# A change to a kernel

A Trainium2 kernel in raw Bass. Each change is traced through the code before it is run; then its result is given, and at the end why.

## The inputs

From the reference program:

~~~python
kernel_name = 'mk_decoder_preln_d2_seqx_r8_85d0f6'
~~~

The reference program's inputs, by name, type and shape:

~~~text
x: float32 [4, 256, 256]
ctx_512: float32 [4, 256, 64]
mask_SxS2_bk1: bool [256, 256]
mask_BxS2_bf0: bool [4, 256]
L0_attn_Wq: float32 [3, 256, 256]
L0_attn_Wk: float32 [3, 256, 256]
L0_attn_Wv: float32 [3, 256, 256]
L0_attn_fc_w: float32 [256, 256]
L0_attn_fc_b: float32 [256]
L0_xattn_W_k: float32 [64, 64]
L0_xattn_b_k: float32 [64]
L0_xattn_ln_gamma: float32 [256]
L0_xattn_ln_beta: float32 [256]
L0_ffn_W_up: float32 [16, 448, 256]
L0_ffn_W_gate: float32 [16, 448, 256]
L0_ffn_W_down: float32 [16, 256, 448]
L0_ffn_gate_inp: float32 [16, 256]
L1_attn_Wq: float32 [256, 256]
L1_attn_Wk: float32 [256, 256]
L1_attn_Wv: float32 [256, 256]
L1_attn_Wb: float32 [256, 16]
L1_attn_bb: float32 [16]
L1_attn_Wo: float32 [256, 256]
L1_xattn_Wq: float32 [64, 64]
L1_xattn_bq: float32 [64]
L1_xattn_Wk: float32 [64, 64]
L1_xattn_bk: float32 [64]
L1_ffn_gate_w: float32 [256, 64]
L1_ffn_gate_proj: float32 [64, 256, 96]
L1_ffn_up_proj: float32 [64, 256, 96]
L1_ffn_down_proj: float32 [64, 96, 256]
~~~

## The kernel

This version passes the check below. Parts that the changes do not touch are left out, as marked.

~~~python
from contextlib import ExitStack
import numpy as np
import concourse.bass as bass
from concourse import mybir
F32 = mybir.dt.float32
F32R = mybir.dt.float32r
BF16 = mybir.dt.bfloat16
F16 = mybir.dt.float16
I32 = mybir.dt.int32
U8 = mybir.dt.uint8
ALU = mybir.AluOpType
ACT = mybir.ActivationFunctionType
AX = mybir.AxisListType
P = 128
B, S, C = 4, 256, 256
TOKENS = B * S
TILES = TOKENS // P
TPB = S // P
KC = C // P
# ... lines 20 to 46 left out
    def link(instruction):
        count[0] += 1
        instruction.then_inc(semaphore, 1)
        engine.wait_ge(semaphore, count[0])
# ... lines 51 to 55 left out
        link(dve.scalar_tensor_tensor(out=t, in0=out, scalar=-0.5, in1=out, op0=ALU.mult, op1=ALU.mult))
        link(dve.tensor_tensor(t, t, v, ALU.mult))
        link(dve.scalar_tensor_tensor(out=out, in0=t, scalar=1.5, in1=out, op0=ALU.add, op1=ALU.mult))
def split_matmul(pe, out, stationary, moving, start, stop):
    for n, (a, b) in enumerate(PASSES):
        last = pe.matmul(out, stationary[a], moving[b], start=start and n == 0, stop=stop and n == 2,
                         skip_group_check=True)
    return last
def prologue(nc, k, io, norm):
    sem = lambda name: stage_semaphore(nc, k, name)
    with ExitStack() as own:
        tmp = lambda name, shape, dt: own.enter_context(nc.sbuf_tensor(name, shape, dt))
# ... lines 68 to 79 left out
        KVT, KV, QX, KX, M_, G_ = range(6)
# ... lines 81 to 83 left out
        with nc.Block() as block:
# ... lines 85 to 103 left out
            def _(pe):
                pe.wait_ge(loaded_ctx, 16 * 7)
                pe.wait_ge(ones_set, 1)
                for n, (kind, i) in enumerate(jobs):
# ... lines 108 to 123 left out
                    else:
                        for e in range(KC):
                            for d in range(KC):
                                left = (wq if kind == M_ else wv)[:, i, d, e * P:(e + 1) * P]
                                right = wk[:, i, d, :] if kind == M_ else fct[:, d, :]
# ... lines 129 to 167 left out
def norm_tensors(nc, k, scope):
    k.norms += 1
    k.xn = scope.enter_context(nc.sbuf_tensor(f"xn_{k.norms}", [P, TILES, C], F32))
    k.xt = [scope.enter_context(nc.sbuf_tensor(f"xt{s}_{k.norms}", [P, KC, TOKENS], F32R)) for s in range(2)]
class LayerNorm:
    def __init__(self, nc, k, name):
        sem = lambda what: stage_semaphore(nc, k, f"{name}_{what}")
# ... lines 175 to 180 left out
        link = make_link(dve, self.step)
# ... lines 182 to 217 left out
        sem = lambda what: stage_semaphore(nc, k, f"{name}_{what}")
# ... lines 219 to 272 left out
    sem = lambda what: stage_semaphore(nc, k, f"a0_{what}")
    with ExitStack() as own:
        tmp = lambda name, shape, dt: own.enter_context(nc.sbuf_tensor(name, shape, dt))
# ... lines 276 to 414 left out
    sem = lambda what: stage_semaphore(nc, k, f"x0_{what}")
    with ExitStack() as own:
        tmp = lambda name, shape, dt: own.enter_context(nc.sbuf_tensor(name, shape, dt))
# ... lines 418 to 514 left out
        last = dve.max(r.top8[:, t, :], logits[:, t, 0:width])
# ... lines 516 to 523 left out
        last = dve.match_replace(chosen[:, t, :], r.top8[:, t, :], logits[:, t, :], -r.least)
# ... lines 525 to 535 left out
PAIRS = E0 // 2
# ... lines 537 to 545 left out
SLOTS = P
# ... lines 547 to 549 left out
ROW = C + E0
# ... lines 551 to 556 left out
class Experts0Tables:
    def __init__(self, nc, k, io, own):
        sem = lambda what: stage_semaphore(nc, k, f"e0_{what}")
        tmp = lambda name, shape, dt: own.enter_context(nc.sbuf_tensor(f"e0_{name}", shape, dt))
# ... lines 561 to 563 left out
        self.before = tmp("before", [P, P], BF16)
        self.ones = tmp("ones", [P, P], BF16)
        self.steps = tmp("steps", [P, TILES], F32)
# ... lines 567 to 577 left out
        self.rows = nc.dram_tensor("e0_rows", (TOKENS + SLOTS, ROW), F32, kind="Internal").ap()
        self.total = nc.dram_tensor("e0_total", (TOKENS + SLOTS, C), F32, kind="Internal").ap()
        self.gate_in, self.gate_split, self.routed = sem("gate_in"), sem("gate_split"), sem("routed")
        self.const_set, self.rows_out, self.total_out = sem("const_set"), sem("rows_out"), sem("total_out")
# ... lines 582 to 585 left out
    def fetch(self, sp, e):
        pair, j, ring = e // 2, e % 2, e % W0RING
        weights_in = self.weights_in[ring]
        for m in range(2):
            whole = self.sources[m][pair].rearrange("p (k n) -> p k n", k=KC)
            to = self.w[:, ring, m * KC * H0:(m + 1) * KC * H0].rearrange("p (k n) -> p k n", k=KC)
            full, rest = H0T * P * j, 2 * H0T * P + H0R * j
            sp.dma_start(to[:, :, 0:H0T * P], whole[:, :, full:full + H0T * P]).then_inc(weights_in, 16)
            sp.dma_start(to[:, :, H0T * P:H0], whole[:, :, rest:rest + H0R]).then_inc(weights_in, 16)
        down, at = self.sources[2][pair], 2 * KC * H0
        sp.dma_start(self.w[:, ring, at:at + H0T * C], down[:, H0T * C * j:H0T * C * (j + 1)]).then_inc(weights_in, 16)
        sp.dma_start(self.w[0:H0R, ring, at + H0T * C:], down[H0R * j:H0R * (j + 1), 2 * H0T * C:]).then_inc(weights_in, 16)
    def prepare(self, pool):
        const_set = self.const_set
        split_gate(pool, self, E0)
        pool.memset(self.before[:], 1.0).then_inc(const_set, 1)
        pool.memset(self.ones[:], 1.0).then_inc(const_set, 1)
        pool.memset(self.upto[:], 1.0).then_inc(const_set, 1)
        pool.memset(self.tokens[:], 1.0).then_inc(const_set, 1)
        pool.memset(self.past[:, :, 0:1], 1.0).then_inc(const_set, 1)
        pool.memset(self.zero[:], 0.0).then_inc(const_set, 1)
        pool.iota(self.steps[:], [[P, TILES]], base=0, channel_multiplier=0,
                  allow_small_or_imprecise_dtypes=True).then_inc(const_set, 1)
        pool.iota(self.index[:], [[1, BLOCKS0_PAD]], base=0, channel_multiplier=0,
                  allow_small_or_imprecise_dtypes=True).then_inc(const_set, 1)
        pool.iota(self.lanes[:], [[1, SLOTS]], base=0, channel_multiplier=0,
                  allow_small_or_imprecise_dtypes=True).then_inc(const_set, 1)
        pool.iota(self.lane_back[:], [[0, 1]], base=0, channel_multiplier=-1,
                  allow_small_or_imprecise_dtypes=True).then_inc(const_set, 1)
# ... lines 615 to 620 stand in the diff
                           pattern=[[1, E0], [-1, E0]], channel_multiplier=0).then_inc(const_set, 1)
        pool.iota(self.tokens[:, :, 0], [[P, TILES]], base=-TOKENS, channel_multiplier=1,
# ... lines 623 to 629 stand in the diff
        sp.wait_ge(norm.normed, TILES)
        sp.dma_start(self.rows[0:TOKENS, 0:C].rearrange("(t p) c -> p t c", p=P), k.xn[:]).then_inc(self.rows_out, 16)
        sp.wait_ge(self.rows_out, 16 * 2)
        sp.wait_ge(self.total_out, 16 * 2)
def experts0(nc, k, io, tables):
    sem = lambda what: stage_semaphore(nc, k, f"e0_{what}")
    with ExitStack() as own:
        tmp = lambda name, shape, dt: own.enter_context(nc.sbuf_tensor(f"e0_{name}", shape, dt))
# ... lines 638 to 678 left out
        with nc.Block() as block:
# ... lines 680 to 832 left out
            def _(dve):
# ... lines 834 to 850 left out
                link(dve.tensor_tensor(wt[:], ex[:], chosen[:], ALU.mult))
                link(dve.tensor_reduce(wsum[:], wt[:], AX.X, ALU.add))
                link(dve.reciprocal(wsum[:], wsum[:]))
# ... lines 854 to 860 stand in the diff
                                       ALU.is_gt))
                link(dve.tensor_reduce(needed[:], over[:], AX.X, ALU.add))
                link(dve.tensor_tensor(summand[:], needed[:].rearrange("p (o e) -> p o e", o=1).broadcast_to([P, E0, E0]),
                                       tables.upto[:], ALU.mult))
                link(dve.tensor_reduce(ends[:], summand[:], AX.X, ALU.add))
                link(dve.tensor_tensor(tables.past[:, :, 1:E0 + 1],
                                       tables.index[:].rearrange("p (b o) -> p b o", o=1).broadcast_to([P, BLOCKS0_PAD, E0]),
                                       ends[:].rearrange("p (o e) -> p o e", o=1).broadcast_to([P, BLOCKS0_PAD, E0]),
# ... lines 869 to 880 left out
                def places(b):
                    some = slice(b, b + CHUNK0)
# ... lines 883 to 897 left out
                def name(b):
# ... lines 899 to 902 left out
                    dve.tensor_tensor(ids[:, b:b + 1], id_back[:, 0:1], tables.lane_spare[:], ALU.add).then_inc(id_set, 1)
# ... lines 904 to 925 left out
HN, HD = 16, 16
BLOCK = 32
# ... lines 928 to 934 stand in the diff
    sem = lambda what: stage_semaphore(nc, k, f"a1_{what}")
    with ExitStack() as own:
        tmp = lambda name, shape, dt: own.enter_context(nc.sbuf_tensor(f"a1_{name}", shape, dt))
# ... lines 938 to 948 stand in the diff
        step, pads, slot_high, slot_done = sem("step"), sem("pads"), sem("slot_high"), sem("slot_done")
        a_turned, scored, maxed, exped = sem("a_turned"), sem("scored"), sem("maxed"), sem("exped")
        a_out = sem("a_out")
        e_turned, et_out, s_ready, s_turn, s_out = (sem("e_turned"), sem("et_out"), sem("s_ready"), sem("s_turn"),
                                                    sem("s_out"))
# ... lines 954 to 960 stand in the diff
            sem("added"))
# ... lines 962 to 964 left out
        not_first = tmp("not_first", [P, TPB], F32)
        inv_pad = tmp("inv", [P, BLOCK + 1, BLOCK], F32)
        inv = inv_pad[:, 0:BLOCK, :]
        with ExitStack() as first:
            norm_tensors(nc, k, first)
            ft = lambda name, shape, dt: first.enter_context(nc.sbuf_tensor(f"a1_{name}", shape, dt))
            w32 = ft("w32", [P, KC, NW + VB], F32)
            w = [ft(f"w{s}", [P, KC, NW + VB], F32R) for s in range(2)]
            tables = ft("tables", [P, TPB, 2, HD], F32)
# ... lines 974 to 976 left out
            def fetch(sp, norm):
# ... lines 978 to 982 left out
                sp.dma_start(tables[:], io["rope"].rearrange("(t p) a d -> p t a d", p=P)).then_inc(w_in, 16)
                sp.dma_start(bb[:], io["a1_bb"].rearrange("(a n) -> a n", a=1).broadcast_to([P, HN])).then_inc(w_in, 16)
                sp.dma_start(wo[:], io["a1_wo"].rearrange("(k p) n -> p k n", p=P)).then_inc(w_in, 16)
            def prepare(pool):
                pool.memset(identb[:], 0.0).then_inc(const_set, 1)
                pool.memset(mask[KK][:], 0.0).then_inc(const_set, 1)
                pool.memset(mask[QK][:], 0.0).then_inc(const_set, 1)
                pool.memset(not_first[:], 1.0).then_inc(const_set, 1)
                pool.memset(inv, 0.0).then_inc(const_set, 1)
                pool.wait_ge(const_set, 5)
                pool.affine_select(out=identb[:], in_=identb[:], compare_op=ALU.not_equal, fill=1.0, base=0,
                                   pattern=[[-1, P]], channel_multiplier=1).then_inc(const_set, 1)
                for kind, op in ((KK, ALU.is_gt), (QK, ALU.is_ge)):
                    pool.affine_select(out=mask[kind][:], in_=mask[kind][:], compare_op=op, fill=MASKED, base=0,
                                       pattern=[[-1, P]], channel_multiplier=1).then_inc(const_set, 1)
                pool.affine_select(out=not_first[:], in_=not_first[:], compare_op=ALU.is_gt, fill=0.0, base=0,
                                   pattern=[[P, TPB]], channel_multiplier=1).then_inc(const_set, 1)
                pool.affine_select(out=inv, in_=inv, compare_op=ALU.not_equal, fill=1.0, base=0,
                                   pattern=[[1, BLOCK], [-1, BLOCK]], channel_multiplier=0).then_inc(const_set, 1)
                pool.wait_ge(w_in, 16 * 7)
                pool.tensor_tensor(w[0][:], w32[:], k.one[:].rearrange("p (a c) -> p a c", a=1)
                                   .broadcast_to([P, KC, NW + VB]), ALU.mult).then_inc(w_split, 1)
                pool.wait_ge(w_split, 1)
                pool.tensor_tensor(w[1][:], w32[:], w[0][:].bitcast(F32), ALU.subtract).then_inc(w_split, 1)
            layernorm(nc, k, "ln3", fetch, prepare)
            with nc.Block() as block:
# ... lines 1009 to 1028 left out
                def _(act):
                    for t in range(TILES):
# ... lines 1031 to 1033 left out
                        act.activation(beta[:, t, :], k.ps[:, 2 * (t % 4) + 1, HN * HD:VB], ACT.Copy).then_inc(v_out, 1)
                @block.vector
                def _(dve):
# ... lines 1037 to 1047 left out
                    dve.tensor_tensor(beta[:], beta[:], bb[:].rearrange("p (a h) -> p a h", a=1).broadcast_to([P, TILES, HN]),
# ... lines 1049 to 1053 left out
        rden = tmp("rden", [P, HN, TPB], F32)
        srow = tmp("srow", [P, B, HN, TPB], F32)
# ... lines 1056 to 1080 stand in the diff
        STEPS = [("D", r, r + 1) for r in range(1, HB)]
        STEPS += [("W", 0, 3), ("W", 3, 6), ("W", 6, 9), ("W", 9, 13), ("W", 13, 16)]
        STEPS += [("Y", 0, 6), ("Y", 6, 10), ("Y", 10, 13), ("Y", 13, 16)]
# ... lines 1084 to 1091 stand in the diff
            @block.gpsimd
            def _(pool):
                pool.memset(slots[:, :, :, 3 * HD:SLOT], 0.0).then_inc(pads, 1)
                pool.memset(u[:], 0.0).then_inc(u_zeroed, 1)
                def slots_low(b, t, type_):
                    pool.wait_ge(slot_high, 3 * (TPB * b + t) + type_ + 1)
                    at = 1 if type_ == RK else 2
                    pool.tensor_tensor(slots[:, type_, :, at * HD:(at + 1) * HD], qk[:, TPB * b + t, min(type_, 1), :, :],
                                       slots[:, type_, :, 0:HD], ALU.subtract).then_inc(slot_done, 1)
                def diagonal(b, n):
                    at, kind, head = pair_of(b, n)
                    pool.wait_ge(exped, at + 1)
                    if n == 0 and b >= 1:
                        pool.wait_ge(de_out, 16 * 4 * b)
                    for q in range(P // BLOCK):
# ... lines 1107 to 1113 stand in the diff
                        if b == 0:
                            slots_low(0, 0, type_)
# ... lines 1116 to 1119 left out
                    pool.wait_ge(blk_in, 16 * (b + 1))
                    pool.wait_ge(s_in, 16 * (b + 1))
                    pool.tensor_tensor(blk, blk, s_blk[:].rearrange("p (r o) -> p r o", o=1).broadcast_to([P, BLOCK, BLOCK]),
                                       ALU.mult).then_inc(scaled, 1)
                    if b + 1 < B:
                        for type_ in range(3):
# ... lines 1126 to 1155 stand in the diff
                    t, type_, part = f // 6, f // 2 % 3, f % 2
                    if f < 2:
                        if b >= 1:
                            pe.wait_ge(et_out, 2 * PAIRS1 * b)
                    else:
                        pe.wait_ge(a_out, 12 * b + f - 1)
                    pe.wait_ge(slot_done, 3 * (TPB * b + t) + type_ + 1)
                    for g in range(4):
                        last = pe.transpose(k.ps[:, 4 + f % 2, g * P:(g + 1) * P],
                                            slots[:, type_, :, :].rearrange("p h s -> p (h s)")
                                            [:, (4 * part + g) * P:(4 * part + g + 1) * P], k.ident[:])
                    last.then_inc(a_turned, 1)
                def scores(b, n):
                    at, kind, head = pair_of(b, n)
# ... lines 1170 to 1174 left out
                    for i in range(2):
                        g, rows = (head + i) // 2, slice(SLOT * i, SLOT * i + 3 * HD)
                        bank = k.ps[:, 2 * (at % 2) + i, :]
                        pe.matmul(bank[:, 0:P], left[rows, g, 0:P], lt[RK][rows, g, 0:P], start=True, stop=False,
                                  skip_group_check=True)
                        pe.matmul(bank[:, P:E1COLS], left[rows, g, P:S], lt[RK][rows, g, 0:S], start=False, stop=False,
                                  skip_group_check=True)
                    for i in range(2):
                        bank = k.ps[:, 2 * (at % 2) + i, :]
                        for col in (0, 2 * P):
                            last = pe.matmul(bank[:, col:col + P], identb[:], mask[kind][:], start=False, stop=True,
                                             skip_group_check=True)
                    last.then_inc(scored, 1)
                def turn_e(b, n):
                    at, kind, head = pair_of(b, n)
                    pe.wait_ge(exped, at + 1)
                    for i in range(2):
# ... lines 1192 to 1196 left out
                        for g in range(3):
                            last = pe.transpose(k.ps[:, 4 + i, g * P:(g + 1) * P],
                                                e[:, at % 2, i, g * P:(g + 1) * P], k.ident[:])
                        last.then_inc(e_turned, 1)
                def turn_s(b):
# ... lines 1202 to 1253 stand in the diff
                        pe.wait_ge(u_out, 16 * (b + 1))
                        pe.wait_ge(et_out, 2 * PAIRS1 * (b + 1))
                        if b + 1 < B:
                            pe.wait_ge(s_out, b + 2)
                    a = et[QK][b % 2]
                    for h in heads:
                        rows = slice(2 * HD * (h % 8 // 2), 2 * HD * (h % 8 // 2 + 1))
# ... lines 1261 to 1281 left out
                pe.wait_ge(const_set, 10)
                for it in range(B + 2):
                    front, back, done = it, it - 1, it - 2
# ... lines 1285 to 1287 left out
                    for n in range(PAIRS1):
                        row = SOLVE[n] if 0 <= back < B and n in SOLVE else -1
                        if done >= 0 and n == PROJECT:
                            project(done)
                        if front < B:
                            scores(front, n)
# ... lines 1294 to 1307 stand in the diff
                        if done >= 0 and n in ATTEND:
                            attend(done, ATTEND[n])
# ... lines 1310 to 1316 left out
            def _(act):
                def slots_high(b, t, type_):
# ... lines 1319 to 1322 left out
                    act.activation(out.bitcast(F32R), qk[:, TPB * b + t, min(type_, 1), :, :]
                                   .rearrange("p h (a d) -> p h a d", a=1).broadcast_to([P, HN, 2, HD]),
                                   ACT.Copy).then_inc(slot_high, 1)
                def exps(b, n):
                    at, kind, head = pair_of(b, n)
# ... lines 1328 to 1333 left out
                    for i in range(2):
                        bank = k.ps[:, 2 * (at % 2) + i, :]
                        for t, cols in ((0, slice(0, P)), (1, slice(P, E1COLS))):
                            last = act.activation(e[:, at % 2, i, cols], bank[:, cols], ACT.Exp,
                                                  bias=nmax[:, kind, head + i, t:t + 1],
                                                  accum_out=den[:, kind, b % 2, head + i, t:t + 1])
                    last.then_inc(exped, 1)
# ... lines 1341 to 1349 stand in the diff
                           .then_inc(et_out, 1)
                def out_slots(b, f):
# ... lines 1352 to 1355 left out
                    act.activation(lt[type_][:, 4 * part:4 * part + 4, t * P:(t + 1) * P],
# ... lines 1357 to 1367 stand in the diff
                    front, done = it, it - 2
# ... lines 1369 to 1373 left out
                    for n in range(PAIRS1):
                        if done >= 0 and n == OUT_DEN:
                            act.wait_ge(den_turned, done + 1)
# ... lines 1377 to 1384 stand in the diff
                            out_e(front, n - 1)
# ... lines 1386 to 1388 left out
                        if n == 10:
# ... lines 1390 to 1392 left out
                            act.activation(s_turned[:], k.ps[0:HN * TPB, 7, 0:P], ACT.Copy).then_inc(s_out, 1)
                    if front < B:
                        out_e(front, PAIRS1 - 1)
            @block.vector
# ... lines 1397 to 1402 stand in the diff
                    pair = k.ps[:, 2 * (at % 2):2 * (at % 2) + 2, :]
                    for t, cols in ((0, slice(0, P)), (1, slice(P, E1COLS))):
                        dve.tensor_reduce(nmax[:, kind, head:head + 2, t], pair[:, :, cols], AX.X, ALU.max, negate=True)\
                           .then_inc(maxed, 1)
                def factors(b):
                    dve.wait_ge(exped, PAIRS1 * b + HN // 2)
                    link(dve.reciprocal(rden[:], den[:, KK, b % 2, :, :]))
# ... lines 1410 to 1417 stand in the diff
                wt = prod[:, W_AT:W_AT + HB * HB].rearrange("p (c j) -> p c j", c=HB)
                def invert(b, steps):
                    for kind, a, z in steps:
# ... lines 1421 to 1425 left out
                        if kind == "D":
                            terms = prod[:, 0:2 * a * a].rearrange("p (g c j) -> p g c j", g=2, c=a)
                            left = inv_d[:, :, 0:a, 0:a]
                            right = l_d[:, :, a:a + 1, 0:a].broadcast_to([P, 2, a, a])
                            to, negate = inv_d[:, :, 0:a, a], True
                        elif kind == "W":
                            terms = prod[:, 0:n * HB * (HB - a)].rearrange("p (c j k) -> p c j k", c=n, j=HB)
                            left = inv[:, a:z, a:HB].rearrange("p c (o k) -> p c o k", o=1).broadcast_to([P, n, HB, HB - a])
                            right = blk[:, HB:BLOCK, a:HB].rearrange("p (o j) k -> p o j k", o=1)\
                                .broadcast_to([P, n, HB, HB - a])
                            to, negate = wt[:, a:z, :], False
                        else:
                            terms = prod[:, 0:HB * n * z].rearrange("p (c i j) -> p c i j", c=HB, i=n)
                            left = wt[:, :, 0:z].rearrange("p c (o j) -> p c o j", o=1).broadcast_to([P, HB, n, z])
                            right = inv[:, HB:HB + z, HB + a:HB + z].rearrange("p (o j) i -> p o i j", o=1)\
                                .broadcast_to([P, HB, n, z])
                            to, negate = inv[:, 0:HB, HB + a:HB + z], True
                        link(dve.tensor_tensor(terms, left, right, ALU.mult))
                        last = dve.tensor_reduce(to, terms, AX.X, ALU.add, negate=negate)
                        if (kind, z) == ("Y", HB):
                            last.then_inc(inverted, 1)
# ... lines 1447 to 1477 stand in the diff
                        dve.wait_ge(wo_product, b)
                    for t in range(TPB):
                        last = dve.tensor_copy(
                            ot[:, :, t * P:(t + 1) * P].rearrange("p c (h d) -> p c h d", h=8),
                            rden[:, :, t:t + 1].rearrange("p (c h) o -> p c h o", c=KC).broadcast_to([P, KC, 8, HD]))
                    last.then_inc(den_ready, 1)
                def weigh_o(b):
# ... lines 1485 to 1487 left out
                    dve.tensor_tensor(flat, k.ps[:, 7, :], flat, ALU.mult).then_inc(o_ready, 1)
# ... lines 1489 to 1492 left out
                for it in range(B + 2):
                    front, back, done = it, it - 1, it - 2
                    if 0 <= back < B:
                        invert(back, IN_TURNS)
                    for n in range(PAIRS1):
                        if 0 <= back < B and n - 1 in SOLVE:
                            for part in parts(back):
# ... lines 1500 to 1509 stand in the diff
                            invert_den(done)
# ... lines 1511 to 1520 left out
def cross1(nc, k, io, weights):
    sem = lambda what: stage_semaphore(nc, k, f"x1_{what}")
    with ExitStack() as own:
        tmp = lambda name, shape, dt: own.enter_context(nc.sbuf_tensor(f"x1_{name}", shape, dt))
# ... lines 1525 to 1540 left out
        def prepare(pool):
            weights.clear_spread(pool)
            pool.wait_ge(mask_cast, 2)
            for b in range(B):
                pool.tensor_tensor(masked[:, TPB * b:TPB * (b + 1), :], query_32[:],
                                   key_32[:, b:b + 1, :].broadcast_to([P, TPB, S]), ALU.add).then_inc(mask_set, 1)
        def convert(act):
            act.wait_ge(mask_in, 32)
            act.activation(query_32[:], query_mask[:], ACT.Copy).then_inc(mask_cast, 1)
            act.activation(key_32[:], key_mask[:], ACT.Copy).then_inc(mask_cast, 1)
# ... lines 1551 to 1585 left out
        sem = lambda what: stage_semaphore(nc, k, f"e1_{what}")
        tmp = lambda name, shape, dt: own.enter_context(nc.sbuf_tensor(f"e1_{name}", shape, dt))
# ... lines 1588 to 1621 left out
    sem = lambda what: stage_semaphore(nc, k, f"e1_{what}")
    with ExitStack() as own:
        tmp = lambda name, shape, dt: own.enter_context(nc.sbuf_tensor(f"e1_{name}", shape, dt))
# ... lines 1625 to 1761 left out
        k.ps = ctx.enter_context(nc.psum_tensor("ps", [P, 8, 512], F32))
        k.x = sb("x", [P, TILES, C], F32)
        k.ident = sb("ident", [P, P], F32)
# ... lines 1765 to 1800 left out
def expert_pairs(w, down=False):
    pairs = w.reshape(PAIRS, 2, H0, C)
    rows = np.concatenate([pairs[:, 0, 0:384], pairs[:, 1, 0:384], pairs[:, 0, 384:], pairs[:, 1, 384:]], axis=1)
# ... lines 1804 to 1809 left out
def rope_tables():
# ... lines 1811 to 1814 left out
    tables = np.stack([np.concatenate([cos, cos], 1), np.concatenate([-sin, sin], 1)], axis=1)
# ... lines 1816 to 1839 left out
def kernel(**inputs):
# ... lines 1841 to 1844 left out
    io = {
        name: nc.dram_tensor(f"in_{name}", a.shape, mybir.dt.from_np(a.dtype), kind="ExternalInput").ap()
# ... lines 1847 to 1851 left out
~~~

## The check

Each version is built for the chip and then run in the instruction-level simulator with its race detector on. The run must end, and the outputs must be finite and agree with the reference within bounds. A version can fail by a data race, a semaphore race, a deadlock, NaN or inf, wrong values, a read of memory that it has not written, or a refusal by the build. The simulator fills memory that was never written with NaN and refuses most reads of bytes that still belong to an earlier tile. The race detector takes semaphore waits and drains, with what follows from them, as order. Queue order serves between TensorE's matmuls and transposes, except in the row-tile case below; on another engine it does not order a compute instruction's write after an earlier compute instruction's read, whatever the distance. It also counts as data races, when nothing orders them, two engines on one PSUM bank and 32-partition quadrant, reads included; two matmuls from different row tiles of one tiling mode into one bank and quadrant; and two Pool instructions in which different Q7 cores both read or both write the same 16 partitions, the cores being counted from each operand's start partition. A wait on an engine's compute instruction covers its earlier compute instructions. Most reads of SBUF or PSUM bytes last written under another tensor's name are refused, padding included.

## Change 1, to the kernel above

~~~diff
--- before.py
+++ after.py
@@ -615,6 +615,7 @@
         pool.iota(self.lane_spare[:], [[0, 1]], base=TOKENS, channel_multiplier=1,
                   allow_small_or_imprecise_dtypes=True).then_inc(const_set, 1)
         pool.wait_ge(const_set, 11)
+        pool.memset(self.steps[:, 0:1], -1.0).then_inc(const_set, 1)
         pool.affine_select(out=self.before[:], in_=self.before[:], compare_op=ALU.is_gt, fill=0.0, base=0,
                            pattern=[[1, P]], channel_multiplier=-1).then_inc(const_set, 1)
         pool.affine_select(out=self.upto[:], in_=self.upto[:], compare_op=ALU.is_ge, fill=0.0, base=0,
@@ -623,7 +624,7 @@
                   allow_small_or_imprecise_dtypes=True).then_inc(const_set, 1)
     def write_rows(self, sp, norm):
         k = self.k
-        sp.wait_ge(self.const_set, 14)
+        sp.wait_ge(self.const_set, 15)
         sp.dma_start(self.rows[TOKENS:TOKENS + SLOTS, :], self.zero[:]).then_inc(self.rows_out, 16)
         sp.dma_start(self.total[TOKENS:TOKENS + SLOTS, :], self.zero[:, 0:C]).then_inc(self.total_out, 16)
         sp.dma_start(self.total[0:TOKENS, :].rearrange("(t p) c -> p t c", p=P), k.x[:]).then_inc(self.total_out, 16)
@@ -854,7 +855,7 @@
                 dve.tensor_tensor(wt[:], wt[:], wsum[:].rearrange("p (t a) -> p t a", a=1).broadcast_to([P, TILES, E0]),
                                   ALU.mult).then_inc(w_ready, 1)
                 dve.wait_ge(ranked, 1)
-                dve.wait_ge(tables.const_set, 14)
+                dve.wait_ge(tables.const_set, 15)
                 counts = k.ps[:, 7, TILES * E0:(TILES + 1) * E0].rearrange("p (e o) -> p e o", o=1)
                 link(dve.tensor_tensor(over[:], counts.broadcast_to([P, E0, TILES]),
                                        tables.steps[:].rearrange("p (o s) -> p o s", o=1).broadcast_to([P, E0, TILES]),
@@ -928,7 +929,9 @@
 SLOT = 64
 GROUPS = HN * SLOT // P
 E1COLS = P + S
+U_AT = E1COLS
 MASKED = -1e30
+BLOCKS1 = S // BLOCK
 LQ, LK, RK = range(3)
 KK, QK = range(2)
 def attention1(nc, k, io):
@@ -938,11 +941,12 @@
         NW = 2 * HN * HD
         VB = HN * HD + HN
         qk = tmp("qk", [P, TILES, 2, HN, HD], F32)
-        v = tmp("v", [P, TILES, HN, HD], F32)
+        et_last = tmp("et11", [P, HN, E1COLS], F32)
+        v = et_last[:].rearrange("p h c -> p (h c)")[:, 0:TILES * HN * HD].rearrange("p (t h d) -> p t h d", t=TILES, h=HN)
         beta = tmp("beta", [P, TILES, HN], F32)
         wo = tmp("wo", [P, KC, C], F32)
-        de = nc.dram_tensor("a1_de", (B, HN, TPB, P // BLOCK, BLOCK, BLOCK), F32, kind="Internal").ap()
-        dy = nc.dram_tensor("a1_dy", (B, HN, TPB, P // BLOCK, BLOCK, BLOCK), F32, kind="Internal").ap()
+        de = nc.dram_tensor("a1_de", (B, 4, HN // 4, TPB, P // BLOCK, BLOCK, BLOCK), F32, kind="Internal").ap()
+        dy = nc.dram_tensor("a1_dy", (B, 4, HN // 4, TPB, P // BLOCK, BLOCK, BLOCK), F32, kind="Internal").ap()
         ds = nc.dram_tensor("a1_ds", (B, HN * TPB, P), F32, kind="Internal").ap()
         w_in, w_split, const_set = sem("w_in"), sem("w_split"), sem("const_set")
         projected, roped, v_out, rotated = sem("projected"), sem("roped"), sem("v_out"), sem("rotated")
@@ -954,7 +958,7 @@
         de_out, ds_out, blk_in, s_in, inverted, dy_out = (sem("de_out"), sem("ds_out"), sem("blk_in"), sem("s_in"),
                                                           sem("inverted"), sem("dy_out"))
         xt_in = [sem("xt_in0"), sem("xt_in1")]
-        c_product, c_out, c_turned, v_ready = sem("c_product"), sem("c_out"), sem("c_turned"), sem("v_ready")
+        v_in, share_in = sem("v_in"), [sem("share_in0"), sem("share_in1")]
         r_product, r_ready, u_product, u_out = sem("r_product"), sem("r_ready"), sem("u_product"), sem("u_out")
         o_product, o_ready, den_ready, den_turned, den_out, wo_product, added = (
             sem("o_product"), sem("o_ready"), sem("den_ready"), sem("den_turned"), sem("den_out"), sem("wo_product"),
@@ -1056,25 +1060,29 @@
         s_turned = tmp("s_turned", [HN * TPB, P], F32)
         s_blk = tmp("s_blk", [P, BLOCK], F32)
         e = tmp("e", [P, 2, 2, E1COLS], F32)
-        dg = tmp("dg", [P, HN, TPB, BLOCK], F32)
+        dg = tmp("dg", [P, 4, HN // 4, TPB, BLOCK], F32)
         blk_pad = tmp("blk", [P, BLOCK + 1, BLOCK], F32)
         blk = blk_pad[:, 0:BLOCK, :]
         prod = tmp("prod", [P, BLOCK * BLOCK], F32)
         u = tmp("u", [P, TPB, HN // 2, 4 * HD], F32)
         u_of = lambda t, h: u[:, t, h // 2, 3 * HD * (h % 2):3 * HD * (h % 2) + HD]
         u_padded = lambda t, h: u[:, t, h // 2, 2 * HD * (h % 2):2 * HD * (h % 2) + 2 * HD]
-        rhs = tmp("rhs", [P, HN, HD], F32)
+        vq = tmp("vq", [P, P // BLOCK, TILES, HN // 4, HD], F32)
+        share = tmp("share", [P, 2, P // BLOCK, HN // 4, TPB], F32)
+        s_by_quarter = tmp("s_by_quarter", [P, 2, 4, HN // 4, TPB], F32)
+        rhs = tmp("rhs", [P, HN // 4, HD], F32)
         ot = tmp("ot", [P, KC, S], F32)
-        et = [[tmp(f"et{kind}{j}", [P, HN, E1COLS], F32) for j in range(2)] for kind in range(2)]
-        xt = [tmp(f"xtri{j}", [P, HN, TPB, BLOCK], F32) for j in range(2)]
+        et = [[et_last if (kind, j) == (QK, 1) else tmp(f"et{kind}{j}", [P, HN, E1COLS], F32) for j in range(2)]
+              for kind in range(2)]
+        xt = [tmp(f"xtri{j}", [P, HN // 4, BLOCKS1, BLOCK], F32) for j in range(2)]
         PAIRS1 = HN
         parts = lambda b: range(2) if b == B - 1 else range(1)
         done_by = lambda b: 2 // len(parts(b))
         heads_of = lambda b, part: range(HN * part // len(parts(b)), HN * (part + 1) // len(parts(b)))
-        chunks_of = lambda b, part: range(part, part + 1) if b == B - 1 else range(KC)
         bank_of = lambda part: 4 if part else 6
         solved = lambda b, s, part: 2 * (8 * b + s - 1) + (part + 1) * done_by(b)
-        rest_solved = lambda b, s, part: 2 * (6 * b + s - (1 if s < 4 else 2)) + (part + 1) * done_by(b)
+        rest_solved = lambda b, s, part: 2 * (7 * b + s - 1) + (part + 1) * done_by(b)
+        quarter = lambda h: slice(BLOCK * (h % 4), BLOCK * (h % 4 + 1))
         pair_of = lambda b, n: (PAIRS1 * b + n, n // (HN // 2), 2 * (n % (HN // 2)))
         HB = BLOCK // 2
         W_AT = 3 * HB * HB
@@ -1084,8 +1092,7 @@
         OWN = {12: STEPS[0:5], 13: STEPS[5:8], 14: STEPS[8:10], 15: STEPS[10:12]}
         IN_TURNS = STEPS[12:22]
         BEFORE = {0: STEPS[22:23], 1: STEPS[23:24]}
-        SOLVE = {6: 0, 7: 1, 8: 2, 9: 3, 11: 4, 12: 5, 13: 6, 14: 7}
-        CROSS = 10
+        SOLVE = {6 + s: s for s in range(BLOCKS1)}
         ATTEND = {0: range(0, 3), 1: range(3, 6), 2: range(6, 9), 3: range(9, 12), 4: range(12, 16)}
         INVERT_DEN, TURN_DEN, OUT_DEN, WEIGH_O, PROJECT, ADD = 0, 1, 2, 5, 6, 7
         with nc.Block() as block:
@@ -1107,7 +1114,7 @@
                         for t in range(TPB):
                             col = (2 * P if t else 0) + BLOCK * q
                             rows = slice(BLOCK * q, BLOCK * (q + 1))
-                            pool.tensor_copy(dg[rows, head:head + 2, t, :], e[rows, at % 2, :, col:col + BLOCK])\
+                            pool.tensor_copy(dg[rows, head % 4:head % 4 + 2, head // 4, t, :], e[rows, at % 2, :, col:col + BLOCK])\
                                 .then_inc(diag_out, 1)
                 for b in range(B):
                     for type_ in range(3):
@@ -1126,30 +1133,41 @@
                             slots_low(b + 1, 0, type_)
             @block.sync
             def _(sp):
+                for q in range(P // BLOCK):
+                    for g in range(4):
+                        sp.dma_start(vq[BLOCK * g:BLOCK * (g + 1), q, :, :, :], v[BLOCK * q:BLOCK * (q + 1), :, g:HN:4, :]).then_inc(v_in, 16)
                 for b in range(B):
                     sp.wait_ge(diag_out, 8 * (HN // 2) * (b + 1))
                     for q in range(P // BLOCK):
-                        sp.dma_start(de[b, :, :, q, :, :].rearrange("h t r c -> r (h t) c"),
-                                     dg[BLOCK * q:BLOCK * (q + 1), :, :, :].rearrange("r h t c -> r (h t) c"))\
+                        sp.dma_start(de[b, :, :, :, q, :, :].rearrange("g i t r c -> r (g i t) c"),
+                                     dg[BLOCK * q:BLOCK * (q + 1), :, :, :, :].rearrange("r g i t c -> r (g i t) c"))\
                           .then_inc(de_out, 16)
                     sp.wait_ge(de_out, 16 * 4 * (b + 1))
                     if b >= 1:
                         sp.wait_ge(inverted, b)
                     sp.dma_start(blk.rearrange("p r c -> p (r c)"),
-                                 de[b].rearrange("h t q r c -> (h t q) (r c)")).then_inc(blk_in, 16)
+                                 de[b].rearrange("g i t q r c -> (g i t q) (r c)")).then_inc(blk_in, 16)
                     sp.wait_ge(s_out, b + 1)
                     sp.dma_start(ds[b], s_turned[:]).then_inc(ds_out, 16)
                     sp.wait_ge(ds_out, 16 * (b + 1))
                     sp.dma_start(s_blk[:], ds[b].rearrange("a (q r) -> (a q) r", q=P // BLOCK)).then_inc(s_in, 16)
+                    if b >= 2:
+                        sp.wait_ge(r_product, 14 * (b - 1))
+                        sp.wait_ge(r_ready, 14 * (b - 1))
+                    for q in range(P // BLOCK):
+                        for g in range(4):
+                            sp.dma_start(share[BLOCK * g:BLOCK * (g + 1), b % 2, q, :, :],
+                                         s_by_quarter[BLOCK * q:BLOCK * (q + 1), b % 2, g, :, :])\
+                              .then_inc(share_in[b % 2], 16)
                     sp.wait_ge(inverted, b + 1)
-                    sp.dma_start(dy[b].rearrange("h t q c r -> (h t q) (c r)"),
+                    sp.dma_start(dy[b].rearrange("g i t q c r -> (g i t q) (c r)"),
                                  inv.rearrange("p c r -> p (c r)")).then_inc(dy_out, 16)
                     sp.wait_ge(dy_out, 16 * (b + 1))
                     if b >= 2:
                         sp.wait_ge(u_product, 16 * (b - 1))
-                    for q in range(P // BLOCK):
-                        sp.dma_start(xt[b % 2][BLOCK * q:BLOCK * (q + 1), :, :, :].rearrange("c h t r -> c (h t) r"),
-                                     dy[b, :, :, q, :, :].rearrange("h t c r -> c (h t) r")).then_inc(xt_in[b % 2], 16)
+                    for g in range(4):
+                        sp.dma_start(xt[b % 2][BLOCK * g:BLOCK * (g + 1), :, :, :].rearrange("c i s r -> c (i s) r"),
+                                     dy[b, g].rearrange("i t q c r -> c (i t q) r")).then_inc(xt_in[b % 2], 16)
             @block.tensor
             def _(pe):
                 def turn_slots(b, f):
@@ -1202,52 +1220,44 @@
                     pe.wait_ge(s_ready, b + 1)
                     if b >= 2:
                         pe.wait_ge(added, b - 1)
-                    pe.transpose(k.ps[0:HN * TPB, 7, 0:P], srow[:, b, :, :].rearrange("p h t -> p (h t)"), k.ident[:])\
+                    pe.transpose(k.ps[0:HN * TPB, 7, 0:P], s_by_quarter[:, b % 2, :, :, :].rearrange("p g i t -> p (g i t)"), k.ident[:])\
                       .then_inc(s_turn, 1)
-                def cross_rest(b, part):
-                    pe.wait_ge(u_out, solved(b, 4, part))
-                    for h in heads_of(b, part):
-                        rows = slice(2 * HD * (h % 8 // 2), 2 * HD * (h % 8 // 2 + 1))
-                        last = pe.matmul(k.ps[rows, bank_of(part), P * (h // 8):P * (h // 8 + 1)], u_padded(0, h),
-                                         et[KK][b % 2][:, h, P:2 * P], start=h % 2 == 0, stop=h % 2 == 1,
-                                         skip_group_check=True)
-                    last.then_inc(c_product, done_by(b))
-                def cross_turn(b, part):
-                    pe.wait_ge(c_out, 2 * b + (part + 1) * done_by(b))
-                    for c in chunks_of(b, part):
-                        last = pe.transpose(k.ps[:, bank_of(part), c * P:(c + 1) * P], ot[:, 0, c * P:(c + 1) * P],
-                                            k.ident[:])
-                    last.then_inc(c_turned, done_by(b))
                 def solve_rest(b, s, part):
                     t, q = s // 4, s % 4
-                    rows = slice(BLOCK * q, BLOCK * (q + 1))
-                    if q == 0:
+                    if s == 0:
                         return
                     pe.wait_ge(u_out, solved(b, s, part))
-                    for h in heads_of(b, part):
+                    a, sums = et[KK][b % 2], k.ps[:, bank_of(part), 0:HN // 4 * HD].rearrange("p (i d) -> p i d", d=HD)
+                    if t == 1:
+                        for h in heads_of(b, part):
+                            last = pe.matmul(sums[quarter(h), h // 4, :], a[:, h, P + BLOCK * q:P + BLOCK * (q + 1)], u_of(0, h),
+                                             start=h // 4 == heads_of(b, part)[0] // 4, stop=q == 0,
+                                             skip_group_check=True)
+                    if q > 0:
                         col = (2 * P if t else 0) + BLOCK * q
-                        last = pe.matmul(k.ps[rows, bank_of(part), h * HD:(h + 1) * HD],
-                                         et[KK][b % 2][0:BLOCK * q, h, col:col + BLOCK], u_of(t, h)[0:BLOCK * q, :],
-                                         start=True, stop=True, skip_group_check=True)
+                        for h in heads_of(b, part):
+                            last = pe.matmul(sums[quarter(h), h // 4, :], a[0:BLOCK * q, h, col:col + BLOCK],
+                                             u_of(t, h)[0:BLOCK * q, :], start=t == 0, stop=True, skip_group_check=True)
                     last.then_inc(r_product, done_by(b))
                 def solve_block(b, s, part):
-                    t, q = s // 4, s % 4
+                    q = s % 4
                     rows = slice(BLOCK * q, BLOCK * (q + 1))
                     if s == 0 and part == 0:
+                        if b == 0:
+                            pe.wait_ge(v_in, 16 * 16)
                         pe.wait_ge(xt_in[b % 2], 16 * 4 * (b // 2 + 1))
                         pe.wait_ge(et_out, 2 * PAIRS1 * b + (HN if b < B - 1 else 2 * HN))
                         if b >= 1:
                             pe.wait_ge(u_out, 16 * b)
                             pe.wait_ge(o_product, b)
                             pe.wait_ge(den_out, b)
-                    if s == 4:
-                        pe.wait_ge(v_ready, 2 * b + (part + 1) * done_by(b))
-                    elif s > 0:
+                    if s > 0:
                         pe.wait_ge(r_ready, rest_solved(b, s, part))
                     for h in heads_of(b, part):
-                        right = rhs[rows, h, :] if q else v[rows, TPB * b + t, h, :]
-                        last = pe.matmul(k.ps[rows, bank_of(part), 256 + h * HD:256 + (h + 1) * HD],
-                                         xt[b % 2][rows, h, t, :], right, start=True, stop=True, skip_group_check=True)
+                        right = rhs[quarter(h), h // 4, :] if s else vq[quarter(h), 0, TPB * b, h // 4, :]
+                        last = pe.matmul(k.ps[quarter(h), bank_of(part), 256 + h // 4 * HD:256 + (h // 4 + 1) * HD],
+                                         xt[b % 2][quarter(h), h // 4, s, :], right, start=True, stop=True,
+                                         skip_group_check=True)
                     last.then_inc(u_product, done_by(b))
                 def attend(b, heads):
                     if heads[0] == 0:
@@ -1294,14 +1304,8 @@
                         if row >= 0:
                             for part in parts(back):
                                 solve_rest(back, row, part)
-                        if 0 <= back < B and n == CROSS:
-                            for part in parts(back):
-                                cross_rest(back, part)
                         if front < B and n >= 1:
                             turn_e(front, n - 1)
-                        if 0 <= back < B and n == CROSS:
-                            for part in parts(back):
-                                cross_turn(back, part)
                         if row >= 0:
                             for part in parts(back):
                                 solve_block(back, row, part)
@@ -1341,9 +1345,11 @@
                 def out_e(b, n):
                     at, kind, head = pair_of(b, n)
                     if b >= 2 and n == 0:
-                        act.wait_ge(r_product, 12 * (b - 1))
+                        act.wait_ge(r_product, 14 * (b - 1))
                     if b >= 2 and n == HN // 2:
                         act.wait_ge(o_product, b - 1)
+                    if b == 1 and n == HN // 2:
+                        act.wait_ge(v_in, 16 * 16)
                     for i in range(2):
                         act.wait_ge(e_turned, 2 * at + i + 1)
                         act.activation(et[kind][b % 2][:, head + i, :], k.ps[:, 4 + i, 0:E1COLS], ACT.Copy)\
@@ -1357,11 +1363,6 @@
                                    k.ps[:, 4 + f % 2, :].rearrange("p (g c) -> p g c", g=4), ACT.Copy)\
                        .then_inc(a_out, 1)
                 act.wait_ge(pads, 1)
-                def out_cross(b):
-                    for part in parts(b):
-                        cols = slice(P * chunks_of(b, part)[0], P * (chunks_of(b, part)[-1] + 1))
-                        act.wait_ge(c_product, 2 * b + (part + 1) * done_by(b))
-                        act.activation(ot[:, 0, cols], k.ps[:, bank_of(part), cols], ACT.Copy).then_inc(c_out, done_by(b))
                 for type_ in range(3):
                     slots_high(0, 0, type_)
                 for it in range(B + 2):
@@ -1377,8 +1378,6 @@
                             act.activation(ot[:].rearrange("p c s -> p (c s)"), k.ps[:, 6, :], ACT.Copy).then_inc(den_out, 1)
                         if front < B:
                             exps(front, n)
-                        if 0 <= it - 1 < B and n == CROSS:
-                            out_cross(it - 1)
                         if front >= B:
                             continue
                         if n >= 1:
@@ -1397,6 +1396,7 @@
             def _(dve):
                 link = make_link(dve, step)
                 dve.wait_ge(u_zeroed, 1)
+                dve.wait_ge(v_in, 16 * 16)
                 def maxima(b, n):
                     at, kind, head = pair_of(b, n)
                     dve.wait_ge(scored, at + 1)
@@ -1410,8 +1410,12 @@
                     s = srow[:, b, :, :]
                     link(dve.tensor_tensor(s, rden[:], beta[:, TPB * b:TPB * (b + 1), :].rearrange("p t h -> p h t"),
                                            ALU.mult))
-                    dve.tensor_tensor(s, s, not_first[:].rearrange("p (a t) -> p a t", a=1).broadcast_to([P, HN, TPB]),
-                                      ALU.mult).then_inc(s_ready, 1)
+                    link(dve.tensor_tensor(s, s, not_first[:].rearrange("p (a t) -> p a t", a=1).broadcast_to([P, HN, TPB]),
+                                           ALU.mult))
+                    if b >= 2:
+                        dve.wait_ge(share_in[b % 2], 16 * 16 * (b // 2))
+                    dve.tensor_copy(s_by_quarter[:, b % 2, :, :, :], s.rearrange("p (i g) t -> p g i t", g=4))\
+                       .then_inc(s_ready, 1)
                 diagonal_of = lambda t: (t[:].rearrange("p r c -> p (r c)").rearrange("p (g m) -> p g m", g=2)
                                          [:, :, 0:HB * BLOCK].rearrange("p g (r c) -> p g r c", r=HB))
                 inv_d, l_d = diagonal_of(inv_pad), diagonal_of(blk_pad)
@@ -1447,31 +1451,30 @@
                         else:
                             link(last)
                 def right_side(b, s, part):
-                    t, q = s // 4, s % 4
-                    rows = slice(BLOCK * q, BLOCK * (q + 1))
                     if s == 0:
                         return
-                    if s == 4:
-                        rows = slice(0, P)
-                        dve.wait_ge(c_turned, 2 * b + (part + 1) * done_by(b))
-                    else:
-                        dve.wait_ge(r_product, rest_solved(b, s, part))
-                    heads = slice(heads_of(b, part)[0], heads_of(b, part)[-1] + 1)
-                    f = srow[rows, b, heads, t:t + 1].broadcast_to([rows.stop - rows.start, len(heads_of(b, part)), HD])
-                    link(dve.tensor_tensor(rhs[rows, heads, :],
-                                           k.ps[rows, bank_of(part), 0:HN * HD].rearrange("p (h d) -> p h d", h=HN)[:, heads, :], f,
-                                           ALU.mult))
-                    v_part = v[rows, TPB * b + t, heads, :]
-                    dve.tensor_tensor(v_part if s == 4 else rhs[rows, heads, :], v_part, rhs[rows, heads, :],
-                                      ALU.subtract).then_inc(v_ready if s == 4 else r_ready, done_by(b))
+                    if s == 1 and part == 0:
+                        dve.wait_ge(share_in[b % 2], 16 * 16 * (b // 2 + 1))
+                    dve.wait_ge(r_product, rest_solved(b, s, part))
+                    some = slice(heads_of(b, part)[0] // 4, (heads_of(b, part)[-1] + 1) // 4)
+                    f = share[:, b % 2, s % 4, some, s // 4:s // 4 + 1].broadcast_to([P, len(heads_of(b, part)) // 4, HD])
+                    link(dve.tensor_tensor(rhs[:, some, :],
+                                           k.ps[:, bank_of(part), 0:HN // 4 * HD].rearrange("p (i d) -> p i d", d=HD)[:, some, :],
+                                           f, ALU.mult))
+                    dve.tensor_tensor(rhs[:, some, :], vq[:, s % 4, TPB * b + s // 4, some, :], rhs[:, some, :], ALU.subtract)\
+                       .then_inc(r_ready, done_by(b))
                 def out_u(b, s, part):
                     t, q = s // 4, s % 4
                     rows = slice(BLOCK * q, BLOCK * (q + 1))
                     dve.wait_ge(u_product, solved(b, s + 1, part))
-                    pairs = slice(heads_of(b, part)[0] // 2, (heads_of(b, part)[-1] + 1) // 2)
-                    dve.tensor_copy(u[rows, t, pairs, :].rearrange("p g (a d) -> p g a d", a=4)[:, :, 0:4:3, :],
-                                    k.ps[rows, bank_of(part), 256:512].rearrange("p (g a d) -> p g a d", a=2, d=HD)[:, pairs, :, :])\
-                       .then_inc(u_out, done_by(b))
+                    first, n = heads_of(b, part)[0] // 4, len(heads_of(b, part)) // 4
+                    for g in range(4):
+                        to = u[rows, t, :, :].rearrange("p (i a) c -> p i a c", a=2)\
+                            [:, first:first + n, g // 2, 3 * HD * (g % 2):3 * HD * (g % 2) + HD]
+                        last = dve.tensor_copy(to, k.ps[BLOCK * g:BLOCK * (g + 1), bank_of(part),
+                                                        256 + first * HD:256 + (first + n) * HD]
+                                               .rearrange("p (i d) -> p i d", d=HD))
+                    last.then_inc(u_out, done_by(b))
                 def invert_den(b):
                     link(dve.reciprocal(rden[:], den[:, QK, b % 2, :, :]))
                     if b >= 1:
@@ -1500,10 +1503,7 @@
                                 out_u(back, SOLVE[n - 1], part)
                         if front < B:
                             maxima(front, n)
-                        if 0 <= back < B and n == CROSS:
-                            for part in parts(back):
-                                right_side(back, 4, part)
-                        if 0 <= back < B and n in SOLVE and SOLVE[n] != 4:
+                        if 0 <= back < B and n in SOLVE:
                             for part in parts(back):
                                 right_side(back, SOLVE[n], part)
                         if done >= 0 and n == INVERT_DEN:
~~~

### Trace

1. Hunks in order.
- `prepare`: a Pool memset of `steps[:, 0:1]`, one more `const_set` increment. `write_rows` and the DVE: waits 14 → 15.
- Constants `U_AT`, `BLOCKS1`.
- `v` becomes a view of `et_last` ("et11"); `de`, `dy` get a leading group axis g.
- Semaphores `c_*` and `v_ready` go; `v_in` and `share_in[2]` come.
- `dg`, `rhs` and `xt` reshaped; `vq`, `share`, `s_by_quarter` new; `rest_solved` uses 7 per batch; `quarter(h)`.
- `SOLVE` becomes n = 6..13; `CROSS` goes.
- Pool `dg` copy; sync DMAs for `vq`, `share`, `de`, `dy`, `xt`.
- PE: `turn_s`, `solve_rest`, `solve_block` (banks 6 and 4); `cross_rest` and `cross_turn` removed.
- ACT: `out_e` waits, `out_cross` removed.
- DVE: `factors`, `right_side`, `out_u`.

2. `const_set`. Eleven increments precede `pool.wait_ge(const_set, 11)`; then memset, two selects and one iota make 15. The memset overwrites column 0 of the `steps` iota, which the wait of 11 covers. Both printed final waits are 15. Any other `const_set` wait would be in lines left out.

3. Effect of -1. `over` tests count > step, so `needed` is at least 1 for each expert. With z empty experts the total is at most E0 + floor((N-(E0-z))/128). Does an empty expert's block break something? Its lanes should name spare rows, which `write_rows` fills with zero. The code of `places` and the block bound are left out, so no fault is shown.

4. Space in the second scope: `v` frees 8192 B and `vq` takes 4·8·4·16·4 = 8192 B. `rhs` falls 1024 → 256; `share` and `s_by_quarter` add 256 each. `xt` stays 4·8·32·4 = 4096 each and `dg` stays 4096. The net is -256 B. During `first`, 16 KiB more is live, but the second scope replaces `first` (about 45 KiB) with three further 24 KiB `et` tensors and more. No shortage.

5. `v` alias. It uses 2048 of 6144 elements, under the same tensor name. The 16 DMAs put `v[32q.., :, g:16:4, :]` into `vq[32g.., q]`, shape [32, 8, 4, 16] on both sides; strides 256 and 64 merge. `v` is finished in the previous Block. The first overwrite is `out_e(1, 8)`, after `act.wait_ge(v_in, 16 * 16)`. PE waits for 256 at b=0, s=0, and DVE waits at its start. The Trainium skill's DMA page says only the full count shows that the data landed; 16 DMAs give 256, and each wait asks for all of it.

6. Block layout. Head h = 4i+g. `dg[rows, head % 4:head % 4 + 2, head // 4, t]` gets two adjacent heads; head is even, so g is 0,1 or 2,3. `blk` partitions are (g i t q). `s_by_quarter` splits h as (i g); its transpose has rows (g i t), and `s_blk` adds q: the same order. `inv` returns through `dy` with that order. `xt[32g+c, i, s, r]` reads `dy[b, g]` as (i t q), and s = 4t+q. Consistent.

7. `s_by_quarter` reuse. `factors(2)` waits `share_in[0]` at 256, the DMAs of batch 0. Does that cover PE's transpose of batch 0? These DMAs follow `sp.wait_ge(s_out, 1)`, and s_out follows the ACT copy that waits on the transpose. Covered. `factors(3)` is the same with `share_in[1]`.

8. `share` reuse. At b=2 the sync queue waits `r_ready` 14; `right_side` increments 7 × 2 in batch 0, so every read of slot 0 is over. The waits are 256 for b=0 and 512 for b=2. The second set cannot feed the first wait, since it is issued after `r_ready` 14. At b=3 the value is 28, the end of batch 1.

9. Counts. For b<3, `rest_solved(b,s)` = 2(7b+s): s=1 gives 2, s=4 gives 8, s=7 gives 14. For b=3 the parts give 42+2s-1 and 42+2s; PE and DVE both run part 0 first. `solved` is unchanged: every s still makes one `u_out` step. `out_e(2,0)` waits 14 and `out_e(3,0)` waits 28, the last `solve_rest` of batches 0 and 1, whose `et[KK]` slot is overwritten.

10. `solve_rest` sums. At s=4 the product over 128 keys uses columns P..P+31, with start for the first i of the part, stop True. At s=5 the same at P+32..P+63, then K=32 with start False. Does a start wipe an earlier head? The PSUM page says the first matmul's flag clears bits over the bank × the written quadrants. Only i = first carries it, one matmul per quadrant; later i find clear bits in disjoint columns and overwrite, and the K=32 pass adds. For t=0, start is True for every h, but nothing is accumulated. The clearing also hits columns 256 up, whose bytes stay and were already read.

11. Row tiles. `solve_rest` at s=1 has row tile 0 into all quadrants g, and `solve_block` has row tile g into quadrant g, both 32×32, bank 6. Queue order is not enough here. `solve_block` waits `r_ready`, which DVE raises after `r_product`; `solve_rest(s+1)` waits `u_out`, raised after `u_product`. Both directions pass through DVE. At s=5 the K=128 and K=32 passes are different tiling modes, both starting at row 0. Part 1 in bank 4 has the same chain; `et_out` 32·3+32 ends ACT's reads of bank 4.

12. `right_side` reads 128 partitions and 64 columns of the bank: all four quadrants were written. Factor `share[:, b%2, s%4, i, s//4]` and value `vq[:, s%4, 2b+s//4]` belong to the same token block. At s=4 this replaces the old update of `v` itself. `rhs` is rewritten only after `out_u(s-1)` has waited `u_product`, so PE's read is over. The two DVE steps are linked.

13. `out_u`. Four copies move partitions 32g..32g+31 to rows 32q..; each has 32 partitions at quadrant starts, one PSUM input, 4-byte data. Pair 2i + g//2 and offset 48(g%2) match `u_of`. The increment is on the fourth copy and covers the earlier ones. Batch b's first write follows `o_product` b, so `attend` of the previous batch has finished with `u`.

14. Removed blocks. `out_cross` took its `ot` use with it, and every `c_*` and `v_ready` wait is gone too; none remains in the printed lines. `ot` is now written by DVE, turned, written by ACT, multiplied in place by DVE in `weigh_o`, then used by the projection, with the `wo_product` wait kept. Bank 6 is taken by the denominator turn at n=1..2, guarded by `den_out` before s=0.

15. Progress. At n=7 PE issues scores, `solve_rest(1)` and `turn_e`, then waits for `r_ready`; DVE does `out_u(0)`, maxima and `right_side(1)`. No wait needs PE's later work. Sync's `share` wait for batch b needs only batch b-2. The last `out_u` is at n=14, inside the 16 trips.

16. Does a later module-level `BLOCKS1` change the shapes? The lines that could define one are left out; the printed value is 8.

17. No fault was met. The riskiest new access is the row-tile change between `solve_rest` and `solve_block` in bank 6, closed by `pe.wait_ge(r_ready, rest_solved(b, s, part))` and the `u_out` wait. The remaining doubt is in the unseen expert code and `const_set` waits. The forecast is a pass.

Verdict before the run: it passes the check (chance of passing: 82 in 100).

### Result

The version passed the check. It also gave the right result on a Trainium2 chip.

## Why change 1 passed

A near version failed with a data race:

~~~text
PsumBankConflict: PSUM bank conflict (core 0): Activation READ(ps) and the earlier PE WRITE(ps) both use PSUM bank 4, partitions 0-31, and nothing orders them: the earlier instruction is PE instruction #2208 and engine Activation is only synchronized with PE instructions through #2199.
Prior Instruction I-9857 :  PE Matmult out=[dt.float32@ps_set+2448:[[4096, 32], [1, 16]]] in=[dt.float32@a1_vq_set+65552:[[2048, 32], [1, 16]], dt.float32@a1_xtri0_set+33024:[[1024, 32], [1, 32]]] start_tensor_calc=True stop_tensor_calc=True tile_size=(32, 32) tile_position=(32, 0) 
[cut]
~~~

From that version to this one (the hunks that bear on the fault; 4 others are left out):

~~~diff
--- before.py
+++ after.py
@@ -1175,6 +1176,4 @@
                         if b >= 1:
                             pe.wait_ge(et_out, 2 * PAIRS1 * b)
-                        if b >= 2:
-                            pe.wait_ge(u_out, 16 * (b - 1))
                     else:
                         pe.wait_ge(a_out, 12 * b + f - 1)
@@ -1233,5 +1232,6 @@
                         for h in heads_of(b, part):
                             last = pe.matmul(sums[quarter(h), h // 4, :], a[:, h, P + BLOCK * q:P + BLOCK * (q + 1)], u_of(0, h),
-                                             start=True, stop=q == 0, skip_group_check=True)
+                                             start=h // 4 == heads_of(b, part)[0] // 4, stop=q == 0,
+                                             skip_group_check=True)
                     if q > 0:
                         col = (2 * P if t else 0) + BLOCK * q
@@ -1256,5 +1256,5 @@
                     for h in heads_of(b, part):
                         right = rhs[quarter(h), h // 4, :] if s else vq[quarter(h), 0, TPB * b, h // 4, :]
-                        last = pe.matmul(k.ps[rows, 3 + h % 4, U_AT + h // 4 * HD:U_AT + (h // 4 + 1) * HD],
+                        last = pe.matmul(k.ps[quarter(h), bank_of(part), 256 + h // 4 * HD:256 + (h // 4 + 1) * HD],
                                          xt[b % 2][quarter(h), h // 4, s, :], right, start=True, stop=True,
                                          skip_group_check=True)
@@ -1469,8 +1469,11 @@
                     dve.wait_ge(u_product, solved(b, s + 1, part))
                     first, n = heads_of(b, part)[0] // 4, len(heads_of(b, part)) // 4
-                    to = u[rows, t, 2 * first:2 * (first + n), :].rearrange("p (i a) (c d) -> p i a c d", a=2, c=4)
-                    of = k.ps[rows, 3:7, U_AT + first * HD:U_AT + (first + n) * HD]\
-                        .rearrange("p (a c) (i d) -> p i a c d", a=2, d=HD)
-                    dve.tensor_copy(to[:, :, :, 0:4:3, :], of).then_inc(u_out, done_by(b))
+                    for g in range(4):
+                        to = u[rows, t, :, :].rearrange("p (i a) c -> p i a c", a=2)\
+                            [:, first:first + n, g // 2, 3 * HD * (g % 2):3 * HD * (g % 2) + HD]
+                        last = dve.tensor_copy(to, k.ps[BLOCK * g:BLOCK * (g + 1), bank_of(part),
+                                                        256 + first * HD:256 + (first + n) * HD]
+                                               .rearrange("p (i d) -> p i d", d=HD))
+                    last.then_inc(u_out, done_by(b))
                 def invert_den(b):
                     link(dve.reciprocal(rden[:], den[:, QK, b % 2, :, :]))
~~~

The easiest break is the bank that `solve_block` writes while ACT still drains the next batch's turned tiles. ACT reads `k.ps[:, 4 + i, 0:E1COLS]` in `out_e` and `4 + f % 2` in the slot copies.

`bank_of(part)` keeps the solve in bank 6 for part 0. Bank 4 serves only part 1, which exists only at b = 3. There `front` is past the last batch, and `pe.wait_ge(et_out, ...)` asks for 96 + 32 = 128, every `out_e` increment.

The near version wrote `k.ps[rows, 3 + h % 4, U_AT + ...]`, so banks 3 to 6. Its message decodes to exactly that: 2448 = 4·512 + 384 + 16, bank 4, head 5, with `vq` and `xtri0` offsets of b = 0, s = 0 and row tile 32. ACT was ordered with PE only through #2199, while the write is #2208. The ACT read is likely one in `out_e`, since the message does not name the line. The extra `u_out` wait in `turn_slots` did not order it.

The deciding rule, two engines on one bank and quadrant with no order, stands in the message and the check. The skill's PSUM page calls it a hardware collision error.

The near version's `start=True` on every t = 1 head would also clear earlier heads' bits before the K = 32 pass. The new condition avoids this; that failure was not run.

The trace in hindsight. Step 11 decided it: it closed part 1 in bank 4 with "`et_out` 32·3+32 ends ACT's reads of bank 4", which is 128. Step 14 adds `den_out` for ACT's read of bank 6. Step 17 ranked row tiles as riskiest, while the near run broke on PE against ACT. Step 10's start flags and the counts in steps 2, 8 and 9 recount correctly. Step 4's "about 45 KiB" is loose: the printed `first` tensors sum to 43,648 bytes, with some lines left out. Steps 2, 3 and 16 rested partly on left-out lines; for this test the result settles the -1 in `steps`, the other `const_set` waits and `BLOCKS1`, on simulator and chip.

To carry over. When a change moves matmul outputs to other PSUM banks, list every engine's reads of those banks in the overlapping batch and find the wait that orders each. Check also which `start` flags clear a bank and quadrant still being accumulated.
